# A change to a kernel

A Trainium2 kernel in raw Bass. Each change is traced through the code before it is run; then its result is given, and at the end why.

## The inputs

From the reference program:

~~~python
kernel_name = 'mk_seq_preln_d1_jaxref_r8_8495e8'
~~~

The reference program's inputs, by name, type and shape:

~~~text
L0_attn_x: float32 [4, 1024, 256]
L0_attn_z: float32 [4, 256, 256]
L0_attn_W_bc: float32 [128, 256]
L0_attn_W_dt: float32 [256, 64]
L0_attn_b_dt: float32 [256]
L0_attn_A_log: float32 [256, 32]
L0_attn_D_param: float32 [256]
L0_ffn_conv_w: float32 [256, 2]
L0_ffn_Wq: float32 [256, 128]
L0_ffn_Wk: float32 [256, 128]
L0_ffn_Wv: float32 [256, 256]
L0_ffn_Wg: float32 [256, 256]
L0_ffn_router_w: float32 [16, 16, 2]
L0_ffn_Wout: float32 [256, 256]
~~~

## The kernel

This version passes the check below. Parts that the changes do not touch are left out, as marked.

~~~python
import math
from contextlib import ExitStack
import concourse.bass as bass
from concourse import mybir
F32 = mybir.dt.float32
BF16 = mybir.dt.bfloat16
ALU = mybir.AluOpType
ACT = mybir.ActivationFunctionType
AX = mybir.AxisListType
B, L, D, N, R = 4, 1024, 256, 32, 64
P = 128
EPS = 1e-5
LT = L // P
# ... lines 14 to 16 left out
TS = 16
# ... lines 18 to 24 left out
GD = D // GROUPS
# ... lines 26 to 28 left out
STEPS = SUBS * GROUPS
UNITS_PER_STEP = UNITS // STEPS
# ... lines 31 to 54 left out
def build(nc, x, W_bc, W_dt, b_dt, A_log, D_param, conv_w, Wq, Wk, Wv, Wg, router_w, Wout, out):
    ctx = ExitStack()
    with ctx:
# ... lines 58 to 76 left out
        STATE_AT = (3 * HALF_CHUNK, 4 * HALF_CHUNK)
# ... lines 78 to 87 left out
        ident = sb("ident", [P, P])
# ... lines 89 to 95 left out
        psum = ctx.enter_context(nc.psum_tensor("psum", [P, 8 * BANK], F32))
        def bank(i, n=1):
            return psum[:, i * BANK:(i + n) * BANK]
        names = """own_made pads_zeroed a_sta_zeroed c_sta_zeroed wv_sum wv_mean
            wv_centred weights_loaded ident_zeroed ident_ready zeros_ready du1_zeroed wT_psum wT_ready weff_psum weff_ready
            a_exp a_split a_stored a_sta_loaded stats_done var_done veps_ready rstd_ready shift_ready
            first_xn xn_ready xnT_psum xnT_ready z_psum z_abs z_taken bc_psum ct_ready cT_psum c_ready sp_exp sp_ln
            first_parts b0_stored u0_stored b_stored d_stored uhi_stored umid_stored ulo_stored
            delta_ready du_ready dhi_ready dres_ready dmid_ready dlo_ready duT_psum duT_taken u_short uhi_ready ures_ready umid_ready
            ulo_ready bhi_ready bres_ready bmid_ready blo_ready xd_ready base_ready half_ready args_ready exp_done
# ... lines 106 to 111 left out
        S = {n: sem(n) for n in names}
        FIRST = {n: i + 1 for i, n in enumerate("delta du dhi dres dmid dlo uhi_short uhi ures umid_short umid ulo".split())}
# ... lines 114 to 336 left out
        def routing_columns(pe):
            pe.wait_ge(S["fw_loaded"], 16 * FLOADS)
            pe.wait_ge(S["exp_done"], CHUNKS * UNITS)
            for a in range(2):
                for h in range(2):
                    tr = nc.tensor.transpose(bank(4)[:, (a * 2 + h) * P:(a * 2 + h + 1) * P],
                                             w_all[:, h * WCOLS + COL_V + a * P:h * WCOLS + COL_V + (a + 1) * P],
                                             ident[:, :])
# ... lines 345 to 347 left out
            for h in range(2):
                for a in range(2):
                    mm = nc.tensor.matmul(bank(5)[:, h * H:(h + 1) * H], wvT[:, (a * 2 + h) * P:(a * 2 + h + 1) * P],
# ... lines 351 to 354 left out
        def phase_f_pe(pe):
            def transposes(lt):
# ... lines 357 to 360 left out
                for h in range(2):
                    for b in range(B):
                        o = (h * B + b) * P
                        tr = nc.tensor.transpose(psum[:, o:o + P], fxn[:, b * D + h * P:b * D + (h + 1) * P],
                                                 ident[:, :])
                    tr.then_inc(S["f_xnT"], 1)
            def project(lt, b, at, col, n):
                for h in range(2):
                    xc = fxcT[lt % 2][:, (h * B + b) * P:(h * B + b + 1) * P]
                    mm = nc.tensor.matmul(psum[:, at:at + n], xc, w_all[:, h * WCOLS + col:h * WCOLS + col + n],
# ... lines 371 to 413 left out
            def gate_transposes(lt):
# ... lines 415 to 419 left out
                for h in range(2):
                    for p in range(B):
                        o = 6 * BANK + (h * B + B - 1 - p) * P
                        tr = nc.tensor.transpose(psum[:, o:o + P], fgt[:, p * D + h * P:p * D + (h + 1) * P],
                                                 ident[:, :])
# ... lines 425 to 433 left out
            for i in range(-1, LT + 2):
                main, ahead, done = 0 <= i < LT, i + 1 < LT, 0 <= i - 2
# ... lines 436 to 439 left out
                if ahead:
# ... lines 441 to 446 left out
                if ahead:
# ... lines 448 to 451 left out
        def copy_routing_columns(act):
            act.wait_ge(S["wvT_psum"], 1)
            nc.scalar.copy(wvT, bank(4)).then_inc(S["wvT_ready"], 1)
            act.wait_ge(S["wvd_psum"], 1)
            nc.scalar.copy(dims(fw_t, COL_DIFF, (WCOLS, 2), (1, H)),
                           bank(5)[:, 0:2 * H].rearrange("p (a h) -> p a h", a=2)).then_inc(S["wvd_ready"], 1)
        def phase_f_act(act):
# ... lines 459 to 467 left out
            def taps(lt):
                for h in range(2):
                    act.wait_ge(S["f_xnT"], 2 * lt + h + 1)
                    nc.scalar.activation(fxc[:, h * BANK:(h + 1) * BANK], bank(h), ACT.Copy,
# ... lines 472 to 477 left out
            def query_silu(lt):
# ... lines 479 to 481 left out
                nc.scalar.activation(fq, bank(4), ACT.Silu).then_inc(S["f_q"], 1)
            def routing(lt):
# ... lines 484 to 488 left out
                nc.scalar.copy(fdf[:, 2 * H:4 * H], bank(4)[:, K1_DF:K1_DF + 2 * H]).then_inc(S["f_df"], 1)
# ... lines 490 to 497 left out
            def gate_silu(lt, half):
# ... lines 499 to 501 left out
                nc.scalar.activation(fg[lt % 2][:, (1 - half) * BANK:(2 - half) * BANK], bank(4 + half), ACT.Silu)\
# ... lines 503 to 508 left out
            def gT_copies(lt):
                for h in range(2):
# ... lines 511 to 513 left out
                    nc.scalar.copy(fgT[:, h * BANK:(h + 1) * BANK], bank(6 + h)).then_inc(S["f_gT"], 1)
            def evacuate(lt):
# ... lines 516 to 518 left out
                nc.scalar.copy(fout[lt % 2], bank(6, 2)).then_inc(S["f_evac"], 1)
            for i in range(-1, LT + 2):
                main, ahead, done = 0 <= i < LT, i + 1 < LT, 0 <= i - 2
                if ahead:
# ... lines 523 to 527 left out
                if ahead:
# ... lines 529 to 532 left out
                if ahead:
# ... lines 534 to 536 left out
                if ahead:
# ... lines 538 to 540 left out
        def phase_f_dve(dve):
# ... lines 542 to 570 left out
            def conv_tap(lt, h):
                dve.wait_ge(S["f_tap"], 2 * lt + h + 1)
                later = fxc[:, h * BANK + P:(h + 1) * BANK]
                V.scalar_tensor_tensor(out=later, in0=bank(h)[:, 0:3 * P], scalar=conv[:, 2 * h:2 * h + 1],
# ... lines 575 to 682 left out
            def last_residual():
# ... lines 684 to 686 left out
                V.tensor_tensor(fout[lt % 2], fy[lt % FY], bank(6, 2), ALU.add).then_inc(S["f_last_out"], 1)
# ... lines 688 to 772 left out
        AHEAD = 2
        FIRST_UNITS = UNITS // GROUPS
        def units_at(start, step):
# ... lines 776 to 779 left out
            at = (step - AHEAD) % STEPS * UNITS_PER_STEP
            return [(int(step >= AHEAD), at + i) for i in range(UNITS_PER_STEP)]
# ... lines 782 to 791 left out
        def _(sp_):
# ... lines 793 to 864 left out
            for cc in range(2):
                for s, made in enumerate(("dhi", "dmid", "dlo")):
                    if cc == 0:
                        sp_.wait_ge(S["first_parts"], FIRST[made])
# ... lines 869 to 954 left out
        def _(pool):
            pool.memset(ident[:, :], 0.0).then_inc(S["ident_zeroed"], 1)
            pool.wait_ge(S["ident_zeroed"], 1)
            pool.affine_select(out=ident[:, :], in_=ident[:, :], compare_op=ALU.not_equal, fill=1.0,
# ... lines 959 to 983 left out
            def b_rest(p, k):
                pool.wait_ge(S["bhi_ready"], p + 1)
# ... lines 986 to 1000 left out
            pool.wait_ge(S["first_parts"], FIRST["ulo"])
# ... lines 1002 to 1019 left out
                    base_sum(p, NEW, xn[NEW])
            def late_piece(p, n):
                if n == 4:
                    b_rest(p, NEW)
                if n == 7:
                    pool.wait_ge(S["sp_ln"], p + 1)
                    pool.tensor_tensor(delta[NEW], delta[NEW], sp[NEW], ALU.add).then_inc(S["delta_ready"], 1)
                if n == 8:
                    pool.wait_ge(S["delta_ready"], p)
                    pool.tensor_tensor(duT[NEW], delta[NEW], xnT[NEW], ALU.mult).then_inc(S["du_ready"], 1)
                if n == 9:
                    b_low(p, NEW)
                if n == 10:
                    pool.wait_ge(S["du_ready"], p)
                    pool.wait_ge(S["dhi_ready"], p)
                    pool.tensor_tensor(delta[NEW], delta[NEW], dparts[NEW][0], ALU.subtract).then_inc(S["dres_ready"], 1)
                if n == 13:
                    pool.wait_ge(S["dmid_ready"], p)
                    pool.tensor_tensor(dparts[NEW][2], delta[NEW], dparts[NEW][1], ALU.subtract)\
                        .then_inc(S["dlo_ready"], 1)
                if n == 15:
                    pool.wait_ge(S["u_short"], 2 * p - 1)
                    pool.tensor_tensor(du[NEW], du[NEW], u_short[NEW], ALU.subtract).then_inc(S["ures_ready"], 1)
                if n == 18:
                    pool.wait_ge(S["u_short"], 2 * p)
                    pool.tensor_tensor(du[NEW], du[NEW], u_short[NEW], ALU.subtract).then_inc(S["ulo_ready"], 1)
            def contraction_columns(c, k, kk, first, lt):
                if not (first and kk < 2):
                    pool.wait_ge(S["contract_done"], 2 * c - 2)
                if kk == 0:
                    pool.wait_ge(S["c_ready"], lt + 1)
                for u in range(TP):
                    pool.tensor_tensor(
                        sub(c_sta[k], 0, P, u * B, (4 * 32 + TP * B, 4), (32, 4), (1, B)),
                        c_cur[:, kk * TC:(kk + 1) * TC].rearrange("p (q j u) -> p q j u", j=4, u=TP)[:, :, :, u]
                        .unsqueeze(3).to_broadcast([P, 4, 4, B]),
                        sub(own_batch, 0, P, 0, (0, 4), (0, 4), (1, B)), ALU.mult)\
                        .then_inc(S["cpad_ready"], 1)
            def m_tile(lt, first, early, late, last):
                for kk in range(CT):
                    c, k = CT * lt + kk, kk % 2
                    start = first and kk == 0
                    for s in range(SUBS):
                        for g in range(GROUPS):
                            G = c * STEPS + s * GROUPS + g
                            unfed = start and s == 0
                            if s == 0:
                                pool.wait_ge(S["exp_done"], c * UNITS + (g + 1) * (UNITS // GROUPS))
                            if not unfed:
                                pool.wait_ge(S["b_ready"], G - 3)
                                pool.wait_ge(S["scan_done"], G - 3)
                            at = decay_at(k, s) + g * GD * TS
                            seg = arena[:, at:at + GD * TS].rearrange("p (d t) -> p d t", t=TS)
                            at = STATE_AT[1 - s] + g * GD * TS
                            before = arena[:, at:at + GD * TS].rearrange("p (d t) -> p d t", t=TS)
                            if unfed:
                                ins = pool.tensor_tensor(carry[:, g, :], zeros[:, :], zeros[:, :], ALU.add)
                            else:
                                ins = pool.tensor_tensor(carry[:, g, :], seg[:, :, 0], before[:, :, TS - 1], ALU.mult)
                            ins.then_inc(S["carry_ready"], 1)
                            pool.wait_ge(S["carry_ready"], G + 1)
                            pool.tensor_tensor(seg[:, :, 0], zeros[:, :], zeros[:, :], ALU.add)\
                                .then_inc(S["decay_reset"], 1)
                            if s == 1 and g == 0:
                                contraction_columns(c, k, kk, first, lt)
                            if late:
                                late_piece(lt + 1, kk * STEPS + s * GROUPS + g)
                            if early:
                                early_piece(lt + 2, kk * STEPS + s * GROUPS + g, first)
                            if last and kk == 2 and s == 1:
                                if g == 0:
                                    pool.wait_ge(S["args_ready"], (c + 1) * UNITS)
                                rope_table(pool, g)
                            if last and kk == 3 and (s, g) == (0, 3):
                                pool.wait_ge(S["args_ready"], CHUNKS * UNITS)
                                constants(pool)
                                routing_weights(pool)
                            if last and kk == 3 and s == 1 and g:
                                turned_keys(pool, g)
            tiles(pool, m_tile)
# ... lines 1100 to 1106 stand in the diff
                                    w_dt_n[:, h * R:(h + 1) * R], ident[:, :])
                last = nc.tensor.transpose(bank(6)[:, h * P:(h + 1) * P], w_bc_n[:, h * P:(h + 1) * P], ident[:, :])
            last.then_inc(S["wT_psum"], 1)
            pe.wait_ge(S["wT_ready"], 1)
            for h in range(2):
# ... lines 1112 to 1117 stand in the diff
                                             ident[:, :])
                tr.then_inc(S["xnT_psum"], 1)
            def z_mul(k, half, at, h):
                return nc.tensor.matmul(bank(at), w_eff[:, h * D + half * P:h * D + (half + 1) * P],
                                        xnT[k][:, h * BANK:(h + 1) * BANK], start=(h == 0), stop=(h == 1))
            def cb_products(k, at):
                for b in range(B):
                    for h in range(2):
                        mm = nc.tensor.matmul(sub(psum, 0, P, at * BANK + b * N, (P, 2), (1, N)),
                                              xnT[k][:, h * BANK + b * P:h * BANK + (b + 1) * P],
                                              w_bcT[:, h * 2 * N:(h + 1) * 2 * N], start=(h == 0), stop=(h == 1))
                mm.then_inc(S["bc_psum"], 1)
            def c_transpose(k, at, o):
                nc.tensor.transpose(bank(at)[:, o:o + P], ct[k], ident[:, :]).then_inc(S["cT_psum"], 1)
            def du_transposes(k, r, at):
                for b in range(2):
                    for h in range(2):
                        o = h * BANK + (2 * r + b) * P
                        tr = nc.tensor.transpose(bank(at)[:, b * D + h * P:b * D + (h + 1) * P], duT[k][:, o:o + P],
                                                 ident[:, :])
                tr.then_inc(S["duT_psum"], 1)
            def first_z(k, half, at):
                z_mul(k, half, at, 0)
                z_mul(k, half, at, 1).then_inc(S["z_psum"], 1)
            pe.wait_ge(S["first_xn"], 1)
            for h in range(2):
                xn_transposes(0, h, h)
            pe.wait_ge(S["weff_ready"], 1)
            pe.wait_ge(S["xnT_ready"], 2)
            for half in range(2):
                first_z(0, half, 2 + half)
            pe.wait_ge(S["first_xn"], 2)
            for h in range(2):
                xn_transposes(1, h, 4 + h)
            pe.wait_ge(S["wT_ready"], 2)
            cb_products(0, 0)
            pe.wait_ge(S["xnT_ready"], 4)
            first_z(1, 0, 6)
            pe.wait_ge(S["ct_ready"], 1)
            c_transpose(0, 1, 0)
            pe.wait_ge(S["first_parts"], FIRST["du"])
            pe.wait_ge(S["z_taken"], 2)
# ... lines 1160 to 1165 stand in the diff
                    pe.wait_ge(S["exp_done"], c * UNITS + u - 1)
                for i in range(UNIT_DG):
                    dg = u * UNIT_DG + i
                    mm = nc.tensor.matmul(
                        psum[:, (4 + u % 2) * BANK + i * P:(4 + u % 2) * BANK + (i + 1) * P],
                        a_sta[0:ROWS, dg * P:(dg + 1) * P],
                        sub(delta_mov[k], 0, ROWS, dg * TC, (TC * DG, DQ), (1, TC)), start=True, stop=True)
                mm.then_inc(S["args_ready"], 1)
                return mm
            def contract(k, s, sets):
                for r in sets:
                    for j in range(4):
                        pi = SETS * s + r
                        mm = nc.tensor.matmul(
                            psum[32 * j:32 * j + 32, 6 * BANK:6 * BANK + TP * D],
                            c_sta[k][:, (pi * 4 + j) * 32:(pi * 4 + j + 1) * 32],
                            sub(arena, 0, P, STATE_AT[s] + TP * (4 * r + j), (TS, D), (1, TP)),
                            start=(pi == 0), stop=(pi == SETS * SUBS - 1), skip_group_check=True)
                return mm
            def own_piece(p, n):
                if n == 0:
                    pe.wait_ge(S["ct_ready"], p + 1)
                    c_transpose(NEW, 7, 2 * P)
            def late_piece(p, n):
                if n == 0:
                    pe.wait_ge(S["z_taken"], 2 * p + 2)
                    cb_products(NEW, 7)
                if n in (8, 10):
                    r = (n - 8) // 2
                    if r == 0:
                        pe.wait_ge(S["bhi_ready"], p + 1)
                        pe.wait_ge(S["du_ready"], p)
                    else:
                        pe.wait_ge(S["duT_taken"], 2 * p + 1)
                    du_transposes(NEW, r, 7)
            def early_piece(p, n):
                if n == 20:
                    pe.wait_ge(S["duT_taken"], 2 * p)
                    pe.wait_ge(S["xn_ready"], p - 1)
                    xn_transposes(NEW, 0, 7)
                if n == 22:
                    pe.wait_ge(S["xnT_ready"], 2 * p + 1)
                    xn_transposes(NEW, 1, 7)
                if n in (24, 26, 28, 30):
                    half, h = (n - 24) // 4, (n - 24) // 2 % 2
                    if half == 0 and h == 0:
                        pe.wait_ge(S["xnT_ready"], 2 * p + 2)
                    if half == 1 and h == 0:
                        pe.wait_ge(S["z_taken"], 2 * p + 1)
                    mm = z_mul(NEW, half, 7, h)
                    if h == 1:
                        mm.then_inc(S["z_psum"], 1)
            pe.wait_ge(md_loaded[0], 16 * MD_LOADS)
            for u in range(FIRST_UNITS):
                mm = decay_args(0, 0, u, u >= 2)
            pe.wait_ge(S["duT_taken"], 2)
            pe.wait_ge(S["bhi_ready"], 1)
            pe.wait_ge(S["c_ready"], 1)
            def m_tile(lt, first, early, late, last):
                for kk in range(CT):
                    c, k = CT * lt + kk, kk % 2
                    start = first and kk == 0
                    pe.wait_ge(mu_loaded[k], 16 * MU_LOADS * (2 * lt + kk // 2 + 1))
                    for s in range(SUBS):
                        for g in range(GROUPS):
                            step = s * GROUPS + g
                            G = c * STEPS + step
                            pair_bank = 2 * (step % 2)
                            if not (start and step < 2):
                                pe.wait_ge(S["scan_done"], G - 1)
                            for half in range(2):
                                for tg in (1, 2, 3, 0):
                                    d0 = g * GD + half * (GD // 2)
                                    o = (pair_bank + half) * BANK + 4 * tg
                                    mm = nc.tensor.matmul(
                                        sub(psum, 0, P, o, (2, 2), (TS, GD // 2), (1, 2)),
                                        b_sta[k][0:ROWS, (s * 4 + tg) * P:(s * 4 + tg + 1) * P],
                                        sub(du_mov[k], 0, ROWS, (s * 4 + tg) * DU_ROW + 2 * d0, (DU_SIDE, 2), (1, GD)),
                                        start=True, stop=True)
                            pe.wait_ge(S["carry_ready"], G + 1)
                            for half in range(2):
                                mm = nc.tensor.matmul(
                                    sub(psum, 0, P, (pair_bank + half) * BANK, (TS, GD // 2)), ident[:, :],
                                    carry[:, g, half * (GD // 2):(half + 1) * (GD // 2)],
                                    start=False, stop=True, skip_group_check=True)
                            mm.then_inc(S["b_ready"], 1)
                            for ahead, u in units_at(start, step):
                                if ahead and last and kk == 3:
                                    continue
# ... lines 1255 to 1260 stand in the diff
                                own_piece(lt, kk * STEPS + step)
                            if early:
                                early_piece(lt + 2, kk * STEPS + step)
                            if not (start and s == 0):
                                ps, pk = (0, k) if s == 1 else (1, 1 - k)
                                if g == 1:
                                    pe.wait_ge(S["scan_done"], G - 1)
                                    if ps == 0:
                                        pe.wait_ge(S["cpad_ready"], TP * (c + 1))
                                        if not start:
                                            pe.wait_ge(S["y_evac"], c)
                                if g % 2 == 1:
                                    mm = contract(pk, ps, [g // 2])
                                if g == 3:
                                    mm.then_inc(S["contract_done"], 1)
            tiles(pe, m_tile)
            routing_columns(pe)
            pe.wait_ge(S["scan_done"], CHUNKS * STEPS)
            contract(1, 1, range(SETS)).then_inc(S["contract_done"], 1)
            phase_f_pe(pe)
        @block.scalar
        def _(act):
            act.wait_ge(S["weights_loaded"], 16 * 5)
            nc.scalar.activation(a_neg, a_log_n, ACT.Exp).then_inc(S["a_exp"], 1)
            act.wait_ge(S["wT_psum"], 1)
            nc.scalar.copy(w_dtT, bank(6)[0:R, 256:512]).then_inc(S["wT_ready"], 1)
            nc.scalar.copy(w_bcT[:, :].rearrange("p (h n) -> p h n", h=2),
                           sub(psum, 0, P, 6 * BANK + R, (P, 2), (1, 2 * N))).then_inc(S["wT_ready"], 1)
            act.wait_ge(S["weff_psum"], 1)
            nc.scalar.copy(w_eff[:, :], bank(7)).then_inc(S["weff_ready"], 1)
            def normalise(p, half):
                act.wait_ge(S["shift_ready"], p - 1)
                for b in (2 * half, 2 * half + 1):
                    ins = nc.scalar.activation(xn[NEW][:, b * D:(b + 1) * D], x_t[NEW][:, b * D:(b + 1) * D],
                                               ACT.Identity, bias=shift[:, b:b + 1], scale=rstd[NEW][:, b:b + 1])
                if half == 1:
                    ins.then_inc(S["xn_ready"], 1)
            def take_xnT(p, k, h, at):
                act.wait_ge(S["xnT_psum"], 2 * p + h + 1)
                nc.scalar.copy(xnT[k][:, h * BANK:(h + 1) * BANK], bank(at)).then_inc(S["xnT_ready"], 1)
            def take_z(p, k, half, at):
                act.wait_ge(S["z_psum"], 2 * p + half + 1)
                cols = slice(half * BANK, (half + 1) * BANK)
                nc.scalar.activation(sp[k][:, cols], bank(at), ACT.Abs, bias=bdt[:, half:half + 1])\
                    .then_inc(S["z_abs"], 1)
                nc.scalar.activation(delta[k][:, cols], bank(at), ACT.Relu, bias=bdt[:, half:half + 1])\
                    .then_inc(S["z_taken"], 1)
            def exp_part(p, k):
                act.wait_ge(S["z_abs"], 2 * p + 2)
                nc.scalar.activation(sp[k], sp[k], ACT.Exp, scale=-1.0).then_inc(S["sp_exp"], 1)
            def ln_part(p, k):
                act.wait_ge(S["sp_exp"], p + 1)
                nc.scalar.activation(sp[k], sp[k], ACT.Ln, bias=1.0).then_inc(S["sp_ln"], 1)
            def take_cb(p, k, at):
                act.wait_ge(S["bc_psum"], p + 1)
                nc.scalar.copy(ct[k], bank(at)[:, P:2 * P]).then_inc(S["ct_ready"], 1)
                nc.scalar.copy(bf[k], bank(at)[:, 0:P])
                nc.scalar.copy(b_blocks(k, 0), by_batch(bank(at)[:, 0:P])).then_inc(S["bhi_ready"], 1)
            def take_c(p, at, o):
                act.wait_ge(S["cT_psum"], p + 1)
                nc.scalar.copy(c_cur[:, :], bank(at)[:, o:o + P]).then_inc(S["c_ready"], 1)
            def b_middle(p, k):
                act.wait_ge(S["bres_ready"], p + 1)
                nc.scalar.copy(b_blocks(k, 1), by_batch(bf[k])).then_inc(S["bmid_ready"], 1)
            def take_du(p, k, r, at):
                act.wait_ge(S["duT_psum"], 2 * p + r + 1)
                nc.scalar.copy(du[k][:, r * BANK:(r + 1) * BANK].rearrange("p (b d q) -> p b d q", b=2, q=DQ),
                               sub(psum, 0, P, at * BANK, (D, 2), (1, DG), (DG, DQ))).then_inc(S["duT_taken"], 1)
            act.wait_ge(S["pads_zeroed"], 2)
            for h in range(2):
                take_xnT(0, 0, h, h)
            for half in range(2):
                take_z(0, 0, half, 2 + half)
            exp_part(0, 0)
            ln_part(0, 0)
            for h in range(2):
                take_xnT(1, 1, h, 4 + h)
            take_cb(0, 0, 0)
            take_c(0, 1, 0)
            act.wait_ge(S["xd_ready"], 1)
# ... lines 1341 to 1346 left out
            for s, ready in enumerate(("uhi", "umid", "ulo")):
                act.wait_ge(S["first_parts"], FIRST[ready])
# ... lines 1349 to 1421 left out
            def first_homes_free(u):
# ... lines 1423 to 1426 left out
                if u == 12:
                    act.wait_ge(S["first_parts"], FIRST["ulo"])
# ... lines 1429 to 1431 left out
            def m_tile(lt, first, early, late, last):
                for kk in range(CT):
                    c, k = CT * lt + kk, kk % 2
                    start = first and kk == 0
                    for step in range(STEPS):
# ... lines 1437 to 1441 left out
                        for ahead, u in units_at(start, step):
                            if ahead and last and kk == 3:
                                continue
                            if ahead and u % (UNITS // GROUPS) == 0:
                                act.wait_ge(S["scan_done"], c * STEPS + u // (UNITS // GROUPS) + 1)
                            if first and kk + ahead == 1:
                                first_homes_free(u)
                            exps(c + ahead, (k + ahead) % 2, u)
# ... lines 1450 to 1462 left out
        def _(dve):
# ... lines 1464 to 1495 left out
            def split(t, parts, high, rest, middle):
                nc.vector.tensor_copy(parts[0], t).then_inc(S["first_parts"], 1)
                dve.wait_ge(S["first_parts"], FIRST[high])
                nc.vector.tensor_tensor(t, t, parts[0], ALU.subtract).then_inc(S["first_parts"], 1)
                dve.wait_ge(S["first_parts"], FIRST[rest])
                nc.vector.tensor_copy(parts[1], t).then_inc(S["first_parts"], 1)
                dve.wait_ge(S["first_parts"], FIRST[middle])
                nc.vector.tensor_tensor(parts[2], t, parts[1], ALU.subtract).then_inc(S["first_parts"], 1)
            def made(high):
                dve.wait_ge(S["first_parts"], FIRST[high])
# ... lines 1506 to 1516 left out
            nc.vector.tensor_tensor(delta[0], delta[0], sp[0], ALU.add).then_inc(S["first_parts"], 1)
            made("delta")
            nc.vector.tensor_tensor(duT[0], delta[0], xnT[0], ALU.mult).then_inc(S["first_parts"], 1)
            nc.vector.tensor_copy(hi, delta[0]).then_inc(S["first_parts"], 1)
            made("dhi")
            nc.vector.tensor_tensor(delta[0], delta[0], hi, ALU.subtract).then_inc(S["first_parts"], 1)
            made("dres")
            nc.vector.tensor_copy(mid, delta[0]).then_inc(S["first_parts"], 1)
            made("dmid")
            dve.wait_ge(S["duT_psum"], 2)
            nc.vector.tensor_tensor(lo, delta[0], mid, ALU.subtract).then_inc(S["first_parts"], 1)
# ... lines 1528 to 1530 left out
            nc.vector.tensor_copy(u_short[0], du[0]).then_inc(S["first_parts"], 1)
            made("uhi_short")
            nc.vector.tensor_copy(hi, u_short[0]).then_inc(S["first_parts"], 1)
            nc.vector.tensor_tensor(du[0], du[0], u_short[0], ALU.subtract).then_inc(S["first_parts"], 1)
            made("ures")
            nc.vector.tensor_copy(u_short[0], du[0]).then_inc(S["first_parts"], 1)
            made("umid_short")
            nc.vector.tensor_copy(mid, u_short[0]).then_inc(S["first_parts"], 1)
            nc.vector.tensor_tensor(lo, du[0], u_short[0], ALU.subtract).then_inc(S["first_parts"], 1)
# ... lines 1540 to 1595 left out
~~~

## The check

Each version is built for the chip and then run in the instruction-level simulator with its race detector on. The run must end, and the outputs must be finite and agree with the reference within bounds. A version can fail by a data race, a semaphore race, a deadlock, NaN or inf, wrong values, a read of memory that it has not written, or a refusal by the build. The simulator fills memory that was never written with NaN and refuses most reads of bytes that still belong to an earlier tile. The race detector takes semaphore waits and drains, with what follows from them, as order. Queue order serves between TensorE's matmuls and transposes, except in the row-tile case below; on another engine it does not order a compute instruction's write after an earlier compute instruction's read, whatever the distance. It also counts as data races, when nothing orders them, two engines on one PSUM bank and 32-partition quadrant, reads included; two matmuls from different row tiles of one tiling mode into one bank and quadrant; and two Pool instructions in which different Q7 cores both read or both write the same 16 partitions, the cores being counted from each operand's start partition. A wait on an engine's compute instruction covers its earlier compute instructions. Most reads of SBUF or PSUM bytes last written under another tensor's name are refused, padding included.

## Change 1, to the kernel above

~~~diff
--- before.py
+++ after.py
@@ -1100,7 +1100,11 @@
             phase_f_pool(pool)
         @block.tensor
         def _(pe):
+            def spare(n, at):
+                for i in range(n):
+                    nc.tensor.matmul(bank(at)[:, 0:P], ident[:, :], ident[:, :], start=True, stop=True)
             pe.wait_ge(S["ident_ready"], 1)
+            spare(12, 3)
             pe.wait_ge(S["weights_loaded"], 16 * 5)
             for h in range(2):
                 nc.tensor.transpose(bank(6)[0:R, 256 + h * P:256 + (h + 1) * P],
@@ -1112,6 +1116,7 @@
                 mm = nc.tensor.matmul(bank(7)[:, h * D:(h + 1) * D], w_bc_n[0:R, h * P:(h + 1) * P],
                                       w_dtT, start=True, stop=True)
             mm.then_inc(S["weff_psum"], 1)
+            spare(4, 3)
             def xn_transposes(k, h, at):
                 for b in range(B):
                     tr = nc.tensor.transpose(bank(at)[:, b * P:(b + 1) * P], xn[k][:, b * D + h * P:b * D + (h + 1) * P],
@@ -1160,6 +1165,10 @@
             for r in range(2):
                 du_transposes(0, r, 2 + r)
             first_z(1, 1, 7)
+            pe.wait_ge(S["bhi_ready"], 1)
+            for made in ("dmid", "dlo", "uhi", "ures", "umid", "ulo"):
+                pe.wait_ge(S["first_parts"], FIRST[made])
+                spare(6, 0)
             pe.wait_ge(S["a_sta_loaded"], 16 * B)
             def decay_args(c, k, u, started):
                 if started:
@@ -1255,6 +1264,8 @@
                                 if ahead and u == 0:
                                     pe.wait_ge(md_loaded[1 - k], 16 * MD_LOADS * (2 * lt + (kk + 1) // 2 + 1))
                                 mm = decay_args(c + ahead, (k + ahead) % 2, u, True)
+                                if start and not ahead:
+                                    spare(1, 7)
                             if late:
                                 late_piece(lt + 1, kk * STEPS + step)
                             if not first:
~~~

### Trace

1. The diff, hunk by hunk.
   - Hunk 1 defines `spare(n, at)`, which is n matmuls of `ident` by `ident` into `bank(at)[:, 0:P]`. It calls `spare(12, 3)` after `ident_ready`.
   - Hunk 2 adds `spare(4, 3)` after the `weff_psum` increment.
   - Hunk 3 adds a wait on `bhi_ready` 1, then six rounds of a `first_parts` wait and `spare(6, 0)`, before `a_sta_loaded`.
   - Hunk 4 adds `spare(1, 7)` after each `decay_args` in chunk 0 when `start and not ahead`, on bank 7, columns 0 to 127.

2. Operands of `spare`. `ident` is F32-sized [128,128] in SBUF; the output is 128 fp32 columns, 512 bytes of one 2 KiB bank. Pool writes `ident` before `ident_ready`, and PE waits on that first. The operands are legal and written.

3. Hunks 1 and 2, bank 3. Does anybody hold bank 3 then? The printed prologue puts the weight transposes in bank 6, `w_eff` in bank 7 and `xn_transposes(0, h, h)` in banks 0 and 1. `first_z(0, half, 2 + half)` first uses bank 3, from PE. Per the Trainium skill's PSUM page, PSUM writes of TensorE land in issue order, and that `z_mul` has `start=True`, so it overwrites. ACT reads bank 3 only after `z_psum` 2. No conflict.

4. Hunk 3, bank 0. Its last content is `cb_products(0, 0)`. `take_cb(0, 0, 0)` reads it with three copies, and the third increments `bhi_ready`. PE waits for 1 before the first spare, and that wait covers the earlier copies. The next writer of bank 0 is PE's step 0 input matmuls, in queue order, with `start=True`. Closed by `pe.wait_ge(S["bhi_ready"], 1)`.

5. Hunk 3, deadlock? `FIRST` gives dmid 5, dlo 6, uhi 8, ures 9, umid 11, ulo 12, and DVE increments in that order. Among the printed waits, `dlo` needs `duT_psum` 2, which PE supplied before the new waits. Stores of the parts are gated on `first_parts` on the SP queue and on ACT. No printed wait in that chain needs `decay_args`. DVE lines 1528 to 1530 are left out; nothing printed makes a cycle.

6. Hunk 4, who uses bank 7 in chunk 0? `first_z(1, 1, 7)` leaves z there for ACT. Then `late_piece(lt + 1, kk * STEPS + step)` with lt = 0 gives p = 1. At n = 0 it runs `pe.wait_ge(S["z_taken"], 2 * p + 2)`, so 4, then `cb_products(NEW, 7)`. This call stands after the unit loop, so spares of step 0 are issued before the `z_taken` 4 wait. Does something earlier cover `take_z` of tile 1? Only `exp_done` or `carry_ready` could, and the place of that `take_z` in the ACT program is left out. This stays open.

7. Later spares against `cb_products`. The products fill bank 7 at columns b*32 and 128 + b*32, so columns 0 to 255, and `mm` raises `bc_psum` to 2. ACT then copies `bank(at)[:, P:2 * P]` and twice `bank(at)[:, 0:P]` in `take_cb`, ending with `bhi_ready` 2. Only tile 0 had its products in the prologue, so tile 1 needs this late piece in tile 0.

8. Are there non-ahead units after step 0? The prologue did `FIRST_UNITS = UNITS // GROUPS`, one group of four. Pool at s = 0 needs `exp_done` of (g+1) groups at step g, so groups 1 to 3 are due by steps 1 to 3. The start branch of `units_at` is left out, but these deadlines and AHEAD = 2 point to spreading them over steps 0 to 2.

9. Step 1 by hand. PE issues the input matmuls, waits `carry_ready` 2, then `decay_args(0, 0, u, True)`, which waits `exp_done` u - 1, then `spare(1, 7)`. The carry of G = 1 rests on `exp_done` of two groups, the units fed by step 0 at the latest. ACT's `take_cb` for tile 1 needs the products issued after those units. No printed wait puts ACT's copies of bank 7 ahead of this spare; PE's own guard, `pe.wait_ge(S["bhi_ready"], p + 1)`, comes only at n = 8.

10. Consequence. The spare writes bank 7 columns 0 to 127, the B half that ACT is about to read or is reading. The PSUM page says a TensorE write and a ScalarE read of one bank and quadrant with no order collide. If the spare lands first, B becomes identity columns and values are wrong too.

11. Weighing. Banks 3 and 0 are closed by queue order and by `bhi_ready`. Bank 7 is not: step 1's spare is unordered with the `take_cb` copies, and step 0's possibly with `take_z`. The detector should report this before outputs are compared. The residual doubt is the left-out `units_at` branch and ACT order. The forecast is a data race on PSUM bank 7.

Verdict before the run: it fails with a data race (chance of passing: 8 in 100).

### Result

The version failed with a data race.

~~~text
PsumBankConflict: PSUM bank conflict (core 0): Activation READ(psum) and the earlier PE WRITE(psum) both use PSUM bank 7, partitions 0-31, and nothing orders them: the earlier instruction is PE instruction #183 and engine Activation is only synchronized with PE instructions through #182.
Prior Instruction I-2700 :  PE Matmult out=[dt.float32@psum_set+3584:[[4096, 128], [1, 128]]] in=[dt.float32@ident_set:[[128, 128], [1, 128]], dt.float32@ident_set:[[128, 128], [1, 128]]] start_tensor_calc=True stop_tensor_calc=True tile_size=(128, 128) tile_position=(0, 0) 
Current Instruction I-6827 : ACT TensorCopy wait:S[bc_psum]>=2 out=[dt.float32@small_set:[[1074, 128], [1, 128]]] in=[dt.float32@psum_set+3712:[[4096, 128], [1, 128]]]  update:S[ct_ready]++1
~~~

## Trying a fix

Step 9 found this: PE #183, I-2700, is `spare(1, 7)`; Activation's I-6827, `take_cb` behind `bc_psum` 2, is synchronized only through #182. Spares need a bank without pending readers: bank 3 in step 0, after `duT_taken` 2; bank 6 afterwards, behind `z_taken` 4.

~~~diff
--- before.py
+++ after.py
@@ -1266,5 +1266,5 @@
                                 mm = decay_args(c + ahead, (k + ahead) % 2, u, True)
                                 if start and not ahead:
-                                    spare(1, 7)
+                                    spare(1, 6 if step else 3)
                             if late:
                                 late_piece(lt + 1, kk * STEPS + step)
~~~

Step 0 writes bank 3 after `duT_taken` 2 and before step 1 overwrites it. Later spares write bank 6 after the `z_taken` 4 wait; contractions start there at step 5, past the exponent deadlines. No wait is added, so no new deadlock arises. The left-out branch of `units_at`, and another fault hidden by the first, are the remaining risks, and they look small. Chance of passing: 90 in 100.

The patched version passed the check.

The run confirms that the moved spares raise no conflict in the simulator; the patched version was not run on a chip. The patch cures the fault: bank 7 loses the spares, every spare stays, and no wait is added. That the later spares end before step 5's contraction rests partly on the left-out start branch of `units_at`, as the forecast says. Hunks 1 to 3 passed together with this patch and were not tested alone.

## Why change 1 failed

The rule is the check's own: two engines on one PSUM bank and 32-partition quadrant need an order, reads included, even where their columns differ. Before the change, PE's next write to bank 7 after tile 1's products was `du_transposes`, held by `pe.wait_ge(S["bhi_ready"], p + 1)` at n = 8.

A chip could be harmed too: the Trainium skill's PSUM page says a TensorE write meeting a ScalarE read there raises an error and spoils data, disjoint columns included. The spare also overwrites B's columns 0 to 127 (not run).

The trace in hindsight. The forecast was right, and step 9 decided it.

One claim goes too far: step 6's "Only `exp_done` or `carry_ready` could" leaves out `pe.wait_ge(S["duT_taken"], 2)`, which stands before step 0 and waits on ACT's `take_du`; the place of that call is left out as well. Step 10 named the B half; the reported read is the `ct` copy, columns 128 to 255, so the bank rule decides, not an overlap.

Step 8's spread over steps 0 to 2 rested on the left-out start branch of `units_at`. The message settles that a spare runs after the products.

The message does not report step 6's doubt about z of tile 1 in bank 7. In the patched version it falls away, since no spare writes bank 7.

To carry over. When filler matmuls are added inside a loop, list every tenant of their PSUM bank over those trips, and check that waits, directly or through a chain, order each filler with another engine's reads and writes of the same bank and quadrant; an increment on the matmul before the filler does not cover it.
